# A change to a kernel

A Trainium2 kernel in Tile. Each change is traced through the code before it is run; then its result is given, and at the end why.

## The inputs

From the reference program:

~~~python
kernel_name = 'mk_conv_preact_d4_conv_nhwc128_9ff2d5'
~~~

The reference program's inputs, by name, type and shape:

~~~text
x: float32 [1, 256, 256, 128]
L0_conv_ln_gamma: float32 [128]
L0_conv_ln_beta: float32 [128]
L0_conv_Wq: float32 [128, 128]
L0_conv_Wk: float32 [128, 128]
L0_conv_Wv: float32 [128, 128]
L0_conv_Wb: float32 [128, 4]
L0_conv_Wg: float32 [128, 128]
L0_conv_Wout: float32 [128, 128]
L1_conv_w_in: float32 [512, 128]
L1_conv_conv_w: float32 [256, 1, 3, 3]
L1_conv_conv_b: float32 [256]
L1_conv_x_proj_w: float32 [4, 40, 256]
L1_conv_dt_w: float32 [4, 256, 8]
L1_conv_dt_b: float32 [4, 256]
L1_conv_A_logs: float32 [1024, 16]
L1_conv_Ds: float32 [1024]
L1_conv_ln_w: float32 [256]
L1_conv_ln_b: float32 [256]
L1_conv_w_out: float32 [128, 256]
L2_conv_fw0: float32 [128, 128, 32, 2]
L2_conv_fw1: float32 [128, 128, 32, 2]
L2_conv_w1: float32 [128, 512]
L2_conv_b1: float32 [512]
L2_conv_w2: float32 [512, 128]
L2_conv_b2: float32 [128]
L3_conv_Wf: float32 [128, 128]
L3_conv_bf: float32 [128]
L3_conv_Wi: float32 [128, 128]
L3_conv_bi: float32 [128]
L3_conv_Wd: float32 [128, 128]
L3_conv_bd: float32 [128]
L3_conv_A_real: float32 [64, 7, 7]
L3_conv_A_imag: float32 [64, 7, 7]
L3_conv_B_real: float32 [64, 7, 7]
L3_conv_B_imag: float32 [64, 7, 7]
~~~

## The kernel

This version passes the check below. Parts that the changes do not touch are left out, as marked.

~~~python
from contextlib import ExitStack
import numpy as np
import concourse.bacc as bacc
import concourse.bass as bass
import concourse.tile as tile
from concourse import mybir
from concourse.bass_utils import run_bass_kernel_spmd
F32 = mybir.dt.float32
AF = mybir.ActivationFunctionType
ALU = mybir.AluOpType
AX = mybir.AxisListType
PSUM = bass.MemoryType.PSUM
DRAM = bass.MemoryType.DRAM
P = 128
S = 256
NPOS = S * S
CH = 512
NCH = NPOS // CH
GN_EPS = 1e-5
LN_EPS = 1e-5
EXP_LN = "natural_log_exp_and_others"
class Ctx:
    def __init__(self, tc, t, pool):
        self.tc, self.nc, self.t = tc, tc.nc, t
        nc = self.nc
        self.ident = load(nc, pool, t["c_ident"], "ident")
        self.avg128 = load(nc, pool, t["c_avg128"], "avg128")
        self.gavg = load(nc, pool, t["c_gavg"], "gavg")
        self.ones = pool.tile([P, P], F32, name="ones")
        nc.vector.memset(self.ones, 1.0)
        self.eps = pool.tile([P, 1], F32, name="eps")
        nc.vector.memset(self.eps, 1e-5)
        self.stats = [pool.tile([P, NCH, 6], F32, name=f"stats{i}") for i in range(2)]
        self.pool = pool
def load(nc, pool, src, name):
    to = pool.tile(list(src.shape), F32, name=name)
    nc.sync.dma_start(to, src)
    return to
def group_norm_coef(c, stats, name):
    nc = c.nc
    ab = c.pool.tile([P, 2], F32, name=f"ab_{name}")
    with c.tc.tile_pool(name=f"gn_{name}", bufs=1) as sb, c.tc.tile_pool(
        name=f"gnp_{name}", bufs=1, space=PSUM
    ) as ps:
        mv = sb.tile([P, 2], F32, name="gn_mv")
        nc.vector.bn_aggr(mv, stats)
        mean = ps.tile([P, 1], F32, name="gn_mean")
        nc.tensor.matmul(mean, c.gavg, mv[:, 0:1], start=True, stop=True)
        off = sb.tile([P, 1], F32, name="gn_off")
        nc.vector.tensor_tensor(off, mv[:, 0:1], mean, ALU.subtract)
        part = sb.tile([P, 1], F32, name="gn_part")
        nc.vector.scalar_tensor_tensor(part, off, off, mv[:, 1:2], ALU.mult, ALU.add)
        var = ps.tile([P, 1], F32, name="gn_var")
        nc.tensor.matmul(var, c.gavg, part, start=True, stop=True)
        sd = sb.tile([P, 1], F32, name="gn_sd")
        nc.scalar.activation(sd, var, AF.Sqrt, bias=c.eps)
# ... lines 57 to 59 left out
def stream_stats(c, x, stats):
    with c.tc.tile_pool(name="xs", bufs=4) as sb:
        for b in range(NPOS // 2048):
            xt = sb.tile([P, 2048], F32, name="xs_t")
            c.nc.sync.dma_start(xt, x[:, bass.ts(b, 2048)])
            for j in range(4):
                c.nc.vector.bn_stats(stats[:, 4 * b + j, :], xt[:, bass.ts(j, CH)])
def layer0(c, x, x1, ab, stats):
    tc, nc, t = c.tc, c.nc, c.t
    BL = 2048
    NB = NPOS // BL
    NH = 4
    with ExitStack() as ctx:
        dram = ctx.enter_context(tc.tile_pool(name="l0_dram", bufs=1, space=DRAM))
        wp = ctx.enter_context(tc.tile_pool(name="l0_w", bufs=1))
        zs = dram.tile([P, NPOS], F32, name="l0_z")
        bs = dram.tile([NH, S, S], F32, name="l0_bias")
# ... lines 77 to 81 left out
        with ExitStack() as a:
            io = a.enter_context(tc.tile_pool(name="l0a_io", bufs=3))
            wk = a.enter_context(tc.tile_pool(name="l0a_wk", bufs=2))
            ps = a.enter_context(tc.tile_pool(name="l0a_ps", bufs=2, space=PSUM))
            for b in range(NB):
                sl = bass.ts(b, BL)
                xt = io.tile([P, BL], F32, name="l0a_x")
                nc.sync.dma_start(xt, x[:, sl])
                nc.vector.tensor_scalar(xt, xt, ab[:, 0:1], ab[:, 1:2], ALU.mult, ALU.add)
                d = wk.tile([P, BL], F32, name="l0a_d")
                var = ps.tile([P, CH], F32, name="l0a_var")
                for j in range(4):
                    cs = bass.ts(j, CH)
                    dp = ps.tile([P, CH], F32, name="l0a_dp")
                    nc.tensor.matmul(dp, cent, xt[:, cs], start=True, stop=True)
                    nc.vector.tensor_copy(d[:, cs], dp)
                    sq = wk.tile([P, CH], F32, name="l0a_sq")
# ... lines 99 to 102 left out
                rs = wk.tile([P, CH], F32, name="l0a_rs")
                nc.scalar.activation(rs, var, AF.Sqrt, bias=c.eps)
                nc.vector.reciprocal(rs, rs)
                bias = wk.tile([NH, BL], F32, name="l0a_bias")
                for j in range(4):
                    cs = bass.ts(j, CH)
                    r = slice(32 * j, 32 * j + 1)
                    bc = ps.tile([P, CH], F32, name="l0a_bc")
# ... lines 111 to 113 left out
                    bp = ps.tile([NH, CH], F32, name="l0a_bp")
# ... lines 115 to 118 left out
        with ExitStack() as a:
            one = a.enter_context(tc.tile_pool(name="l0b_one", bufs=1))
            io = a.enter_context(tc.tile_pool(name="l0b_io", bufs=2))
            wk = a.enter_context(tc.tile_pool(name="l0b_wk", bufs=2))
            ps_s = a.enter_context(tc.tile_pool(name="l0b_s", bufs=1, space=PSUM))
            ps_1 = a.enter_context(tc.tile_pool(name="l0b_1", bufs=1, space=PSUM))
            bias = one.tile([P, NH, 2, S], F32, name="l0b_bias")
# ... lines 126 to 129 left out
            for b in range(NB):
                sl = bass.ts(b, BL)
                z = io.tile([P, BL], F32, name="l0b_z")
                nc.sync.dma_start(z, zs[:, sl])
                xt = io.tile([P, BL], F32, name="l0b_x")
                nc.sync.dma_start(xt, x[:, sl])
                q = wk.tile([P, BL], F32, name="l0b_q")
                k = wk.tile([P, BL], F32, name="l0b_k")
                g = wk.tile([P, BL], F32, name="l0b_g")
                v = wk.tile([P, 16, P], F32, name="l0b_v")
                for j in range(4):
                    cs = bass.ts(j, CH)
                    mm = ps_1.tile([P, CH], F32, name="l0b_mm")
                    nc.tensor.matmul(mm, w["g"], z[:, cs], start=True, stop=True)
                    nc.scalar.activation(g[:, cs], mm, AF.Sigmoid)
                for j in range(4):
                    cs = bass.ts(j, CH)
                    mm = ps_1.tile([P, CH], F32, name="l0b_mm")
                    nc.tensor.matmul(mm, w["q"], z[:, cs], start=True, stop=True)
                    nc.scalar.activation(q[:, cs], mm, AF.Copy, scale=float(1.0 / np.sqrt(32)))
                    mm = ps_1.tile([P, CH], F32, name="l0b_mm")
                    nc.tensor.matmul(mm, w["k"], z[:, cs], start=True, stop=True)
                    nc.vector.tensor_copy(k[:, cs], mm)
                    mm = ps_1.tile([P, 4, P], F32, name="l0b_mm")
# ... lines 154 to 158 left out
                for r in range(8):
                    rows = bass.ts(r, S)
                    if r % 2 == 0:
                        gated = wk.tile([P, CH], F32, name="l0b_gated")
                    sc = ps_s.tile([P, NH, 2, S], F32, name="l0b_sc")
# ... lines 164 to 173 left out
                    e = wk.tile([P, 2 * NH, S], F32, name="l0b_e")
# ... lines 175 to 177 left out
                    top = wk.tile([P, 2 * NH], F32, name="l0b_top")
                    nc.vector.tensor_reduce(top, e, AX.X, ALU.max, negate=True)
                    den = wk.tile([P, 2 * NH], F32, name="l0b_den")
# ... lines 181 to 188 left out
                    op = ps_1.tile([P, S], F32, name="l0b_op")
                    at = []
                    for kt in range(2):
                        tp = ps_1.tile([P, NH, 2, P], F32, name="l0b_tp")
# ... lines 193 to 197 left out
                        ts_ = wk.tile([P, NH, S], F32, name=f"l0b_at{kt}")
# ... lines 199 to 210 left out
                    if r % 2 == 1:
                        j = r // 2
                        cs = bass.ts(j, CH)
                        mm = ps_1.tile([P, CH], F32, name="l0b_mm")
# ... lines 215 to 218 left out
def conv_block(c, x1, ab, xc, xct):
    tc, nc, t = c.tc, c.nc, c.t
    R = 32
    with ExitStack() as a:
        one = a.enter_context(tc.tile_pool(name="l1a_one", bufs=1))
        xp_ = a.enter_context(tc.tile_pool(name="l1a_x", bufs=1))
        wk = a.enter_context(tc.tile_pool(name="l1a_wk", bufs=2))
        ps = a.enter_context(tc.tile_pool(name="l1a_ps", bufs=4, space=PSUM))
        win = one.tile([P, 256], F32, name="l1a_win")
        nc.sync.dma_start(win, t["l1_win"][:, 0:256])
        taps = one.tile([P, 9, 256], F32, name="l1a_taps")
# ... lines 230 to 232 left out
        for b in range(S // R):
            h0 = b * R
            lo, hi = max(h0 - 1, 0), min(h0 + R + 1, S)
            xp = xp_.tile([P, R + 2, S + 2], F32, name="l1a_xp")
# ... lines 237 to 242 left out
            nc.sync.dma_start(inner, x1[:, lo * S : hi * S].rearrange("p (h w) -> p h w", w=S))
            nc.vector.tensor_scalar(inner, inner, ab[:, 0:1], ab[:, 1:2], ALU.mult, ALU.add)
            for dh in range(2):
                ds_ = slice(dh * P, dh * P + P)
                o = wk.tile([P, R, S], F32, name="l1a_o")
                for r in range(0, R, 2):
                    mm = ps.tile([P, 2, S], F32, name="l1a_mm")
                    for tap in range(9):
# ... lines 251 to 257 left out
                        )
                    nc.scalar.activation(o[:, r : r + 2], mm, AF.Silu, bias=cb[:, dh : dh + 1])
                nc.sync.dma_start(xc[ds_, h0 * S : (h0 + R) * S], o.rearrange("p h w -> p (h w)"))
                ot = wk.tile([P, S, R], F32, name="l1a_ot")
                nc.gpsimd.tensor_copy(ot, o.rearrange("p h w -> p w h"))
                nc.sync.dma_start(
                    xct[ds_].rearrange("p (w h) -> p w h", h=S)[:, :, h0 : h0 + R], ot
                )
def scan_pass(c, k, src, prev, dst, w):
    tc, nc = c.tc, c.nc
    rev = k >= 2
    BL = 1024
    NB = src.shape[1] // BL
    NJ = BL // CH
    G = 4
    with ExitStack() as a:
        st = a.enter_context(tc.tile_pool(name=f"l1b_st{k}", bufs=1))
        io = a.enter_context(tc.tile_pool(name=f"l1b_io{k}", bufs=2))
        bcp = a.enter_context(tc.tile_pool(name=f"l1b_bc{k}", bufs=3))
        wk = a.enter_context(tc.tile_pool(name=f"l1b_wk{k}", bufs=2))
        dram = a.enter_context(tc.tile_pool(name=f"l1b_dr{k}", bufs=3, space=DRAM))
        ps2 = a.enter_context(tc.tile_pool(name=f"l1b_p2{k}", bufs=2, space=PSUM))
        ps1 = a.enter_context(tc.tile_pool(name=f"l1b_p1{k}", bufs=1, space=PSUM))
        state = st.tile([P, 2, 16], F32, name="l1b_state")
        nc.vector.memset(state, 0.0)
        for b in range(NB - 1, -1, -1) if rev else range(NB):
            sl = bass.ts(b, BL)
            xc = io.tile([P, 2, BL], F32, name="l1b_xc")
            nc.sync.dma_start(xc, src[:, sl].rearrange("(h p) t -> p h t", p=P))
            yo = io.tile([P, 2, BL], F32, name="l1b_yo")
            if rev:
                nc.sync.dma_start(yo, prev[:, sl].rearrange("(h p) t -> p h t", p=P))
            xd = io.tile([40, BL], F32, name="l1b_xd")
            for j in range(NJ):
                cs = bass.ts(j, CH)
                mm = ps2.tile([P, CH], F32, name="l1b_mm")
                for dh in range(2):
                    nc.tensor.matmul(
                        mm[:40], w["xproj"][:, dh, k, :], xc[:, dh, cs], start=dh == 0, stop=dh == 1
                    )
                nc.scalar.copy(xd[:, cs], mm[:40])
            bc = dram.tile([32, BL], F32, name="l1b_bc")
            nc.sync.dma_start(bc, xd[8:40])
            for j in range(NJ - 1, -1, -1) if rev else range(NJ):
                cs = bass.ts(j, CH)
                delta, du, y = [], [], []
                for dh in range(2):
                    mm = ps2.tile([P, CH], F32, name="l1b_mm")
                    nc.tensor.matmul(
                        mm, w["dt"][:, k, dh * P : dh * P + P], xd[0:8, cs], start=True, stop=True
                    )
                    big = wk.tile([P, CH], F32, name="l1b_big")
                    tail = wk.tile([P, CH], F32, name="l1b_tail")
                    dtb = w["dtb"][:, k, dh : dh + 1]
                    nc.scalar.activation(tail, mm, AF.Abs, bias=dtb)
                    nc.scalar.activation(big, mm, AF.Relu, bias=dtb)
                    nc.scalar.activation(tail, tail, AF.Exp, scale=-1.0)
                    nc.scalar.activation(tail, tail, AF.Ln, bias=1.0)
                    dl = wk.tile([P, CH], F32, name=f"l1b_dl{dh}")
                    nc.gpsimd.tensor_tensor(dl, big, tail, ALU.add)
                    u = ps1.tile([P, CH], F32, name=f"l1b_du{dh}")
                    nc.vector.tensor_tensor(u, dl, xc[:, dh, cs], ALU.mult)
                    yp = ps1.tile([P, CH], F32, name=f"l1b_y{dh}")
                    if rev:
                        nc.tensor.matmul(yp, c.ident, yo[:, dh, cs], start=True, stop=False)
                    else:
                        nc.tensor.matmul(yp, w["dsum"][:, k, dh], xc[:, dh, cs], start=True, stop=False)
                    delta.append(dl)
                    du.append(u)
                    y.append(yp)
                for n0 in range(0, 16, G):
                    bb = bcp.tile([P, G, CH], F32, name="l1b_bb")
                    nc.sync.dma_start(bb, bc[n0 : n0 + G, cs][None].to_broadcast([P, G, CH]))
                    cc = bcp.tile([P, G, CH], F32, name="l1b_cc")
                    nc.sync.dma_start(cc, bc[16 + n0 : 16 + n0 + G, cs][None].to_broadcast([P, G, CH]))
                    for dh in range(2):
                        db = wk.tile([P, G, CH], F32, name="l1b_db", bufs=3)
                        nc.vector.tensor_tensor(
                            db, bb, du[dh][:, None, :].to_broadcast([P, G, CH]), ALU.mult
                        )
                        h = wk.tile([P, G, CH], F32, name="l1b_h", bufs=3)
                        for i in range(G):
                            n = n0 + i
                            da = ps2.tile([P, CH], F32, name="l1b_da")
                            nc.scalar.activation(da, delta[dh], AF.Exp, scale=w["A"][:, k, dh, n : n + 1])
                            h_, a_, d_ = h[:, i], da[:, :], db[:, i]
                            if rev:
                                h_, a_, d_ = h_[:, ::-1], a_[:, ::-1], d_[:, ::-1]
                            nc.vector.tensor_tensor_scan(
                                h_, a_, d_, state[:, dh, n : n + 1], ALU.mult, ALU.add
                            )
                        nc.scalar.copy(state[:, dh, n0 : n0 + G], h[:, :, 0 if rev else CH - 1])
                        hc = wk.tile([P, G, CH], F32, name="l1b_hc")
                        nc.gpsimd.tensor_tensor(hc, h, cc, ALU.mult)
                        for i in range(G):
                            nc.tensor.matmul(
                                y[dh], c.ident, hc[:, i], start=False, stop=n0 + i == 15
                            )
                for dh in range(2):
                    nc.scalar.copy(yo[:, dh, cs], y[dh])
            nc.sync.dma_start(dst[:, sl].rearrange("(h p) t -> p h t", p=P), yo)
def scan_weights(c, pool):
    nc, t = c.nc, c.t
    w = {
        "xproj": load(nc, pool, t["l1_xproj"], "l1_xproj"),
        "dt": load(nc, pool, t["l1_dtw"], "l1_dtw"),
        "dtb": load(nc, pool, t["l1_dtb"], "l1_dtb"),
        "A": load(nc, pool, t["l1_alog"], "l1_A"),
    }
    nc.scalar.activation(w["A"], w["A"], AF.Exp)
    nc.vector.tensor_scalar(w["A"], w["A"], -1.0, None, ALU.mult)
    ds_ = load(nc, pool, t["l1_ds"], "l1_ds")
    both = pool.tile([P, 2, 2], F32, name="l1_both")
    nc.vector.tensor_tensor(both, ds_[:, 0:2], ds_[:, 2:4], ALU.add)
    w["dsum"] = pool.tile([P, 2, 2, P], F32, name="l1_dsum")
    for k in range(2):
        for dh in range(2):
            nc.vector.tensor_scalar(w["dsum"][:, k, dh], c.ident, both[:, k, dh : dh + 1], None, ALU.mult)
    return w
def scan_end(c, x1, ab, y02, y13, x2p, stats):
    tc, nc, t = c.tc, c.nc, c.t
    R, BL = 32, 2048
    with ExitStack() as a:
        one = a.enter_context(tc.tile_pool(name="l1c_one", bufs=1))
        big = a.enter_context(tc.tile_pool(name="l1c_big", bufs=3))
        io = a.enter_context(tc.tile_pool(name="l1c_io", bufs=2))
        wk = a.enter_context(tc.tile_pool(name="l1c_wk", bufs=2))
        ps2 = a.enter_context(tc.tile_pool(name="l1c_p2", bufs=2, space=PSUM))
        ps1 = a.enter_context(tc.tile_pool(name="l1c_p1", bufs=1, space=PSUM))
        wz = one.tile([P, 256], F32, name="l1c_wz")
        nc.sync.dma_start(wz, t["l1_win"][:, 256:512])
        wo = load(nc, one, t["l1_wout"], "l1c_wo")
        lnw = load(nc, one, t["l1_lnw"], "l1c_lnw")
        lnb = load(nc, one, t["l1_lnb"], "l1c_lnb")
        avg = load(nc, one, t["c_avg256"], "l1c_avg")
        for hb in range(S // R):
            yt = []
            for dh in range(2):
                ytd = big.tile([P, S, R], F32, name="l1c_yt")
# ... lines 397 to 401 left out
            for rb in range(R // 8):
                b = hb * (R // 8) + rb
                sl = bass.ts(b, BL)
                y = io.tile([P, 2, BL], F32, name="l1c_y")
                nc.sync.dma_start(y, y02[:, sl].rearrange("(h p) t -> p h t", p=P))
                xt = io.tile([P, BL], F32, name="l1c_x")
                nc.sync.dma_start(xt, x1[:, sl])
                xn = wk.tile([P, BL], F32, name="l1c_xn", bufs=1)
                nc.vector.tensor_scalar(xn, xt, ab[:, 0:1], ab[:, 1:2], ALU.mult, ALU.add)
                sz = wk.tile([P, 2, BL], F32, name="l1c_sz", bufs=1)
                for dh in range(2):
# ... lines 413 to 416 left out
                    for j in range(4):
                        mm = ps2.tile([P, CH], F32, name="l1c_mm")
# ... lines 419 to 422 left out
                var = ps1.tile([P, CH], F32, name="l1c_var")
                for j in range(4):
                    cs = bass.ts(j, CH)
                    mean = ps1.tile([P, CH], F32, name="l1c_mean")
                    for dh in range(2):
                        nc.tensor.matmul(mean, avg, y[:, dh, cs], start=dh == 0, stop=dh == 1)
                    for dh in range(2):
                        nc.vector.tensor_tensor(y[:, dh, cs], y[:, dh, cs], mean, ALU.subtract)
                        sq = wk.tile([P, CH], F32, name="l1c_sq")
# ... lines 432 to 435 left out
                rs = wk.tile([P, CH], F32, name="l1c_rs")
                nc.scalar.activation(rs, var, AF.Sqrt, bias=c.eps)
                nc.vector.reciprocal(rs, rs)
                for j in range(4):
                    cs = bass.ts(j, CH)
                    r = slice(32 * j, 32 * j + 1)
                    bc = ps1.tile([P, CH], F32, name="l1c_bc")
                    nc.tensor.matmul(bc, c.ones[r], rs[r], start=True, stop=True)
                    out = ps1.tile([P, CH], F32, name="l1c_out")
                    for dh in range(2):
                        yc = y[:, dh, cs]
                        nc.vector.tensor_tensor(yc, yc, bc, ALU.mult)
                        nc.scalar.activation(
                            yc, yc, AF.Identity, scale=lnw[:, dh : dh + 1], bias=lnb[:, dh : dh + 1]
                        )
                        nc.gpsimd.tensor_tensor(yc, yc, sz[:, dh, cs], ALU.mult)
                        nc.tensor.matmul(out, wo[:, dh], yc, start=dh == 0, stop=dh == 1)
                    x2 = wk.tile([P, CH], F32, name="l1c_x2")
                    nc.vector.tensor_tensor(x2, out, xt[:, cs], ALU.add)
                    nc.vector.bn_stats(stats[:, 4 * b + j, :], x2)
                    tp = ps2.tile([P, 4, P], F32, name="l1c_tp")
                    for i in range(4):
                        nc.tensor.transpose(tp[:, i], x2[:, bass.ts(i, P)], c.ident)
                    xo = wk.tile([P, 4, P], F32, name="l1c_xo")
                    nc.scalar.copy(xo, tp)
                    nc.sync.dma_start(
                        x2p[bass.ds(b * BL + j * CH, CH)].rearrange("(i p) c -> p i c", p=P), xo
                    )
def layer1(c, x1, x2p, ab, stats):
    tc = c.tc
    with ExitStack() as ctx:
        dram = ctx.enter_context(tc.tile_pool(name="l1_dram", bufs=1, space=DRAM))
        xc = dram.tile([256, NPOS], F32, name="l1_xc")
        xct = dram.tile([256, NPOS], F32, name="l1_xct")
        y = [dram.tile([256, NPOS], F32, name=f"l1_y{k}") for k in range(4)]
        conv_block(c, x1, ab, xc, xct)
        with tc.tile_pool(name="l1_w", bufs=1) as wp:
            tc.keep_in_program_order(c.nc.scalar.preload_act_table_set(EXP_LN))
            w = scan_weights(c, wp)
            for k in (0, 2, 1, 3):
                scan_pass(c, k, (xc, xct)[k % 2], y[k % 2], y[k], w)
        scan_end(c, x1, ab, y[2], y[3], x2p, stats)
def spectral_axis(c, axis, x2p, ab, fwd, wt, ys):
    tc, nc = c.tc, c.nc
    n = f"l2{'yx'[axis]}"
    with ExitStack() as a:
        one = a.enter_context(tc.tile_pool(name=f"{n}_one", bufs=1))
        io = a.enter_context(tc.tile_pool(name=f"{n}_io", bufs=3))
        wk = a.enter_context(tc.tile_pool(name=f"{n}_wk", bufs=2))
        ps = a.enter_context(tc.tile_pool(name=f"{n}_ps", bufs=3, space=PSUM))
        xf = one.tile([P, 64, S], F32, name="l2_xf")
        for b in range(S // 8):
            xt = io.tile([P, 2, 8, P], F32, name="l2_xt")
            if axis == 0:
                for nt in range(2):
                    nc.sync.dma_start(
                        xt[:, nt], x2p.rearrange("(m n p) c -> n p m c", n=2, p=P)[nt, :, bass.ts(b, 8)]
                    )
            else:
                nc.sync.dma_start(
                    xt, x2p.rearrange("(m p n) c -> p m n c", p=P, n=S)[:, :, bass.ts(b, 8)]
                )
            mm = ps.tile([P, 8, 64], F32, name="l2_mm")
            for i in range(8):
                for nt in range(2):
                    nc.tensor.matmul(mm[:, i], xt[:, nt, i], fwd[:, nt], start=nt == 0, stop=nt == 1)
            nc.vector.tensor_scalar(
                xf[:, :, bass.ts(b, 8)], mm.rearrange("p i f -> p f i"), ab[:, 0:1], None, ALU.mult
            )
        dc = one.tile([P, 1], F32, name="l2_dc")
        nc.vector.tensor_scalar(dc, ab[:, 1:2], float(np.sqrt(S)), None, ALU.mult)
        nc.vector.tensor_scalar(xf[:, 0], xf[:, 0], dc, None, ALU.add)
        for g in range(4):
            w4 = wk.tile([P, 8, 4, P], F32, name="l2_w4")
            src = wt[:, bass.ts(g, 8)]
            nc.sync.dma_start(w4[:, :, 0:2], src)
            nc.vector.tensor_scalar(w4[:, :, 2], w4[:, :, 1], -1.0, None, ALU.mult)
            nc.gpsimd.tensor_copy(w4[:, :, 3], w4[:, :, 0])
            yo = [wk.tile([P, 8, 2, P], F32, name=f"l2_yo{mt}") for mt in range(2)]
            for i in range(8):
                f = 2 * (8 * g + i)
                for mt in range(2):
                    mm = ps.tile([P, 2, P], F32, name="l2_mx")
                    for part in range(2):
                        nc.tensor.matmul(
                            mm,
                            xf[:, f + part, bass.ts(mt, P)],
                            w4[:, i, 2 * part : 2 * part + 2],
                            start=part == 0,
                            stop=part == 1,
                        )
                    nc.scalar.copy(yo[mt][:, i], mm)
            for mt in range(2):
                nc.sync.dma_start(
                    ys[bass.ts(mt, P), bass.ts(g, 16)], yo[mt].rearrange("p f r o -> p (f r) o")
                )
def layer2(c, x2p, x3, ab, stats):
    tc, nc, t = c.tc, c.nc, c.t
    with ExitStack() as ctx:
        dram = ctx.enter_context(tc.tile_pool(name="l2_dram", bufs=1, space=DRAM))
        one = ctx.enter_context(tc.tile_pool(name="l2_one", bufs=1))
        ys = [dram.tile([S, 64, P], F32, name=f"l2_ys{i}") for i in range(2)]
        xx = dram.tile([S, S, P], F32, name="l2_xx")
# ... lines 539 to 545 left out
        with ExitStack() as a:
            io = a.enter_context(tc.tile_pool(name="l2i_io", bufs=3))
            ps = a.enter_context(tc.tile_pool(name="l2i_ps", bufs=4, space=PSUM))
            for b in range(S // 16):
                yt = io.tile([64, 16, P], F32, name="l2i_y")
                nc.sync.dma_start(yt, ys[1][bass.ts(b, 16)].rearrange("n f o -> f n o"))
                for mt in range(2):
                    o = io.tile([P, 16, P], F32, name="l2i_o")
                    for g in range(4):
                        mm = ps.tile([P, 4, P], F32, name="l2i_mm")
# ... lines 556 to 564 left out
        with ExitStack() as a:
            io = a.enter_context(tc.tile_pool(name="l2f_io", bufs=2))
            wk = a.enter_context(tc.tile_pool(name="l2f_wk", bufs=2))
            ps = a.enter_context(tc.tile_pool(name="l2f_ps", bufs=2, space=PSUM))
            for b in range(S // 8):
                yt = io.tile([64, 8, P], F32, name="l2f_y")
                nc.sync.dma_start(yt, ys[0][bass.ts(b, 8)].rearrange("m f o -> f m o"))
                xv = io.tile([P, 16, P], F32, name="l2f_xx")
# ... lines 573 to 575 left out
                xt = io.tile([P, 16, P], F32, name="l2f_x")
                nc.sync.dma_start(xt, x2p.rearrange("(i p) c -> p i c", p=P)[:, bass.ts(b, 16)])
                xo = io.tile([P, 2048], F32, name="l2f_xo")
                for j in range(4):
                    hp = ps.tile([P, CH], F32, name="l2f_hp")
# ... lines 581 to 592 left out
                    hs = wk.tile([P, CH], F32, name="l2f_hs")
                    nc.vector.tensor_copy(hs, hp)
                    act = wk.tile([P, 4, CH], F32, name="l2f_act")
                    for q in range(4):
                        fp = ps.tile([P, CH], F32, name="l2f_fp")
# ... lines 598 to 602 left out
                    op = ps.tile([P, CH], F32, name="l2f_op")
# ... lines 604 to 613 left out
def kernel_spectra(c, dram_t):
    tc, nc, t = c.tc, c.nc, c.t
    with ExitStack() as a:
        one = a.enter_context(tc.tile_pool(name="l3k_one", bufs=1))
        wk = a.enter_context(tc.tile_pool(name="l3k_wk", bufs=2))
        ps = a.enter_context(tc.tile_pool(name="l3k_ps", bufs=2, space=PSUM))
# ... lines 620 to 622 left out
        for ut in range(2):
            us = bass.ts(ut, P)
            o = wk.tile([P, 2, 7, 2, 2, 64], F32, name="l3k_o")
            for q0, nq in ((0, 4), (4, 3)):
                qs = slice(q0, q0 + nq)
                re = ps.tile([P, nq, 2, 64], F32, name="l3k_re")
                nc.tensor.matmul(re, phase[:, 0, us], kr[:, qs], start=True, stop=False)
                nc.tensor.matmul(re, phase[:, 1, us], ki[:, qs], start=False, stop=True)
                im = ps.tile([P, nq, 2, 64], F32, name="l3k_im")
# ... lines 632 to 641 left out
def layer3(c, x3, out, ab):
    tc, nc, t = c.tc, c.nc, c.t
    NT = 8
    BL = NT * P
    with ExitStack() as a:
        dram = a.enter_context(tc.tile_pool(name="l3_dram", bufs=1, space=DRAM))
        one = a.enter_context(tc.tile_pool(name="l3_one", bufs=1))
        spec = dram.tile([S, 14, 256], F32, name="l3_spec")
        kernel_spectra(c, spec)
        io = a.enter_context(tc.tile_pool(name="l3_io", bufs=2))
        wk = a.enter_context(tc.tile_pool(name="l3_wk", bufs=2))
        tmp = a.enter_context(tc.tile_pool(name="l3_tmp", bufs=1))
        ps_g = a.enter_context(tc.tile_pool(name="l3_pg", bufs=3, space=PSUM))
        ps_s = a.enter_context(tc.tile_pool(name="l3_ps", bufs=2, space=PSUM))
        ps_r = a.enter_context(tc.tile_pool(name="l3_pr", bufs=1, space=PSUM))
        wall = one.tile([P, 4, P], F32, name="l3_wall")
        ball = one.tile([1, 3, P], F32, name="l3_ball")
# ... lines 659 to 664 left out
        tiny = one.tile([P, 1], F32, name="l3_tiny")
        nc.vector.memset(tiny, 1e-8)
        def swapped(m):
            return m[:, :, ::-1]
        for b in range(NPOS // BL):
            sl = bass.ts(b, BL)
            xt = io.tile([P, BL], F32, name="l3_x")
            nc.sync.dma_start(xt, x3[:, sl])
            tu = io.tile([14, 4, 256], F32, name="l3_tu")
            nc.sync.dma_start(tu, spec[bass.ts(b, 4)].rearrange("u r f -> r u f"))
            xn = wk.tile([P, BL], F32, name="l3_xn")
            nc.vector.tensor_scalar(xn, xt, ab[:, 0:1], ab[:, 1:2], ALU.mult, ALU.add)
            sp = wk.tile([P, NT, 4, 64], F32, name="l3_sp")
            fi = wk.tile([P, NT, 4, 64], F32, name="l3_fi")
            dx = wk.tile([P, NT, 4, 64], F32, name="l3_dx")
            for i in range(NT):
                if i % 2 == 0:
                    sps = ps_s.tile([P, 2, 256], F32, name="l3_sps")
# ... lines 683 to 689 left out
            amp = wk.tile([P, NT, 2, 64], F32, name="l3_amp")
            nc.scalar.activation(amp, sp[:, :, 0:2], AF.Square)
            mag = tmp.tile([P, NT, 64], F32, name="l3_mag")
            nc.gpsimd.tensor_tensor(mag, amp[:, :, 0], amp[:, :, 1], ALU.add)
            nc.scalar.activation(mag, mag, AF.Sqrt, bias=tiny)
            sg = tmp.tile([P, NT, 64], F32, name="l3_sg")
            nc.scalar.activation(sg, mag, AF.Sigmoid)
            for i in range(NT):
                gp = ps_g.tile([P, 8, 64], F32, name="l3_gp")
# ... lines 699 to 706 left out
            aa = wk.tile(full, F32, name="l3_aa")
            nc.gpsimd.tensor_tensor(aa, sp[:, :, 0:2], sg[:, :, None].to_broadcast(full), ALU.mult)
            tc.keep_in_program_order(nc.scalar.preload_act_table_set(EXP_LN))
            tail = wk.tile(full, F32, name="l3_tail")
# ... lines 711 to 713 left out
            gi = wk.tile(full, F32, name="l3_gi")
# ... lines 715 to 717 left out
            v = wk.tile(full, F32, name="l3_v")
            u = wk.tile(full, F32, name="l3_u")
# ... lines 720 to 724 left out
            p = wk.tile(full, F32, name="l3_p")
            q = wk.tile(full, F32, name="l3_q")
# ... lines 727 to 731 left out
            for step in range(4):
                m1 = wk.tile(full, F32, name="l3_m1")
                m2 = wk.tile(full, F32, name="l3_m2")
# ... lines 735 to 738 left out
                if step < 3:
                    tr = tmp.tile(half, F32, name="l3_tr")
                    qq = tmp.tile(half, F32, name="l3_qq")
                    nc.gpsimd.tensor_tensor(tr, p[:, :, 0], p[:, :, 1], ALU.add)
                    nc.gpsimd.tensor_tensor(qq, q[:, :, 0], q[:, :, 1], ALU.mult)
                    p2 = wk.tile(full, F32, name="l3_p")
                    q2 = wk.tile(full, F32, name="l3_q")
# ... lines 746 to 749 left out
            o = io.tile([P, NT, P], F32, name="l3_o")
            for g in range(NT // 4):
                rp = ps_r.tile([P, 4, P], F32, name="l3_rp")
# ... lines 753 to 761 left out
def program(tc, t, out):
    with ExitStack() as ctx:
        pool = ctx.enter_context(tc.tile_pool(name="shared", bufs=1))
        dram = ctx.enter_context(tc.tile_pool(name="dram", bufs=1, space=DRAM))
        c = Ctx(tc, t, pool)
        x1 = dram.tile([P, NPOS], F32, name="x1")
        x2p = dram.tile([NPOS, P], F32, name="x2p")
        x3 = dram.tile([P, NPOS], F32, name="x3")
# ... lines 770 to 773 left out
        layer3(c, x3, out, group_norm_coef(c, c.stats[1], "3"))
def constants():
    eye = np.eye(P)
    k = np.arange(32)
# ... lines 778 to 784 left out
    got = {
# ... lines 786 to 792 left out
        "c_phase_h": np.stack([np.cos(ph), np.sin(ph), -np.sin(ph)], 1),
        "c_phase_w": np.concatenate([np.cos(ph), np.sin(ph)], 0),
    }
    return {n: np.ascontiguousarray(v, dtype=np.float32) for n, v in got.items()}
def laid_out(i):
    l0 = {n: i[f"L0_conv_{n}"] for n in ("ln_gamma", "ln_beta", "Wq", "Wk", "Wv", "Wb", "Wg", "Wout")}
    l1 = {
        n: i[f"L1_conv_{n}"]
        for n in (
            "w_in", "conv_w", "conv_b", "x_proj_w", "dt_w", "dt_b", "A_logs", "Ds", "ln_w", "ln_b", "w_out"
        )
    }
# ... lines 805 to 809 left out
    got = {
        "x": i["x"].reshape(NPOS, P).T,
        "l0_gamma": l0["ln_gamma"].reshape(P, 1),
        "l0_beta": l0["ln_beta"].reshape(P, 1),
        "l0_wq": l0["Wq"],
        "l0_wk": l0["Wk"],
# ... lines 816 to 818 left out
        "l0_wb": l0["Wb"],
        "l1_win": l1["w_in"].T,
        "l1_conv": l1["conv_w"].reshape(256, 9).T,
        "l1_convb": l1["conv_b"].reshape(2, P).T,
        "l1_xproj": l1["x_proj_w"].transpose(2, 0, 1).reshape(2, P, 4, 40).transpose(1, 0, 2, 3),
        "l1_dtw": l1["dt_w"].transpose(2, 0, 1),
        "l1_dtb": l1["dt_b"].reshape(4, 2, P).transpose(2, 0, 1),
        "l1_alog": l1["A_logs"].reshape(4, 2, P, 16).transpose(2, 0, 1, 3),
        "l1_ds": l1["Ds"].reshape(4, 2, P).transpose(2, 0, 1),
        "l1_lnw": l1["ln_w"].reshape(2, P).T,
        "l1_lnb": l1["ln_b"].reshape(2, P).T,
        "l1_wout": l1["w_out"].T.reshape(2, P, P).transpose(1, 0, 2),
        "l2_fw0": l2["fw0"].transpose(0, 2, 3, 1),
        "l2_fw1": l2["fw1"].transpose(0, 2, 3, 1),
        "l2_w1": l2["w1"],
        "l2_b1": l2["b1"].reshape(4, P).T,
        "l2_w2": l2["w2"].reshape(4, P, P).transpose(1, 0, 2),
        "l2_b2": l2["b2"].reshape(P, 1),
        "l3_kr": np.stack([l3["A_real"], l3["B_real"]]).transpose(2, 3, 0, 1),
        "l3_ki": np.stack([l3["A_imag"], l3["B_imag"]]).transpose(2, 3, 0, 1),
    }
    for n in "fid":
        got[f"l3_w{n}"] = l3[f"W{n}"]
        got[f"l3_b{n}"] = l3[f"b{n}"].reshape(1, P)
    return {n: np.ascontiguousarray(v) for n, v in got.items()}
def kernel(**inputs):
    arrays = {**laid_out({n: np.asarray(v) for n, v in inputs.items()}), **constants()}
    nc = bacc.Bacc("TRN2", target_bir_lowering=False, num_devices=1)
    t = {
        n: nc.dram_tensor(f"in_{n}", a.shape, mybir.dt.from_np(a.dtype), kind="ExternalInput").ap()
        for n, a in arrays.items()
    }
    out = nc.dram_tensor("out", (NPOS, P), F32, kind="ExternalOutput").ap()
    with tile.TileContext(nc) as tc:
        program(tc, t, out)
    r = run_bass_kernel_spmd(nc, [{f"in_{n}": a for n, a in arrays.items()}], core_ids=[0])
    return r.results[0]["out"].reshape(1, S, S, P)
~~~

## The check

Each version is built for the chip and then run in the instruction-level simulator with its race detector on. The run must end, and the outputs must be finite and agree with the reference within bounds. A version can fail by a data race, a semaphore race, a deadlock, NaN or inf, wrong values, a read of memory that it has not written, or a refusal by the build. The simulator fills memory that was never written with NaN and refuses most reads of bytes that still belong to an earlier tile. Tile gives a tile its slot at its first write; tiles of one tag take their slots in the order in which the code first writes them, while other ready work may be reordered; a deadlock over slots is found when the kernel is built.

## Change 1, to the kernel above

~~~diff
--- before.py
+++ after.py
@@ -263,105 +263,238 @@
                 nc.sync.dma_start(
                     xct[ds_].rearrange("p (w h) -> p w h", h=S)[:, :, h0 : h0 + R], ot
                 )
-def scan_pass(c, k, src, prev, dst, w):
+def scan_stream(c, xc2, y, w):
     tc, nc = c.tc, c.nc
-    rev = k >= 2
-    BL = 1024
-    NB = src.shape[1] // BL
-    NJ = BL // CH
-    G = 4
+    G, BL, NG = 4, 1024, 8
+    on_pool = (2, 4, 6)
+    chunks = []
+    for k in range(4):
+        order = range(NCH - 1, -1, -1) if k >= 2 else range(NCH)
+        chunks += [(k, i) for i in order]
+    N = len(chunks)
     with ExitStack() as a:
-        st = a.enter_context(tc.tile_pool(name=f"l1b_st{k}", bufs=1))
-        io = a.enter_context(tc.tile_pool(name=f"l1b_io{k}", bufs=2))
-        bcp = a.enter_context(tc.tile_pool(name=f"l1b_bc{k}", bufs=3))
-        wk = a.enter_context(tc.tile_pool(name=f"l1b_wk{k}", bufs=2))
-        dram = a.enter_context(tc.tile_pool(name=f"l1b_dr{k}", bufs=3, space=DRAM))
-        ps2 = a.enter_context(tc.tile_pool(name=f"l1b_p2{k}", bufs=2, space=PSUM))
-        ps1 = a.enter_context(tc.tile_pool(name=f"l1b_p1{k}", bufs=1, space=PSUM))
-        state = st.tile([P, 2, 16], F32, name="l1b_state")
-        nc.vector.memset(state, 0.0)
-        for b in range(NB - 1, -1, -1) if rev else range(NB):
-            sl = bass.ts(b, BL)
+        st = a.enter_context(tc.tile_pool(name="l1b_st", bufs=1))
+        io = a.enter_context(tc.tile_pool(name="l1b_io", bufs=2))
+        bcp = a.enter_context(tc.tile_pool(name="l1b_bc", bufs=3))
+        wk = a.enter_context(tc.tile_pool(name="l1b_wk", bufs=2))
+        dram = a.enter_context(tc.tile_pool(name="l1b_dr", bufs=4, space=DRAM))
+        ps2 = a.enter_context(tc.tile_pool(name="l1b_p2", bufs=2, space=PSUM))
+        ps1 = a.enter_context(tc.tile_pool(name="l1b_p1", bufs=1, space=PSUM))
+        states = [st.tile([P, 2, 16], F32, name=f"l1b_state{k}") for k in range(4)]
+        xds = [st.tile([64, CH], F32, name=f"l1b_xd{i}") for i in range(3)]
+        for s in states:
+            nc.vector.memset(s, 0.0)
+        for xd in xds:
+            nc.vector.memset(xd[32:64], 1.0)
+        ys = [ps1.tile([P, CH], F32, name=f"l1b_y{dh}") for dh in range(2)]
+        dus = [ps1.tile([P, CH], F32, name=f"l1b_du{dh}") for dh in range(2)]
+        blocks, bcs, bbs, ccs, mms, tails, dls, dbs, hs, hcs = ({} for _ in range(10))
+        def cols(ch):
+            return bass.ds(chunks[ch][1] * CH % BL, CH)
+        def load_block(ch):
+            if ch >= N:
+                return
+            k, i = chunks[ch]
+            sl = bass.ts(i * CH // BL, BL)
             xc = io.tile([P, 2, BL], F32, name="l1b_xc")
-            nc.sync.dma_start(xc, src[:, sl].rearrange("(h p) t -> p h t", p=P))
+            nc.sync.dma_start(xc, xc2[k % 2][:, sl].rearrange("(h p) t -> p h t", p=P))
             yo = io.tile([P, 2, BL], F32, name="l1b_yo")
-            if rev:
-                nc.sync.dma_start(yo, prev[:, sl].rearrange("(h p) t -> p h t", p=P))
-            xd = io.tile([40, BL], F32, name="l1b_xd")
-            for j in range(NJ):
-                cs = bass.ts(j, CH)
-                mm = ps2.tile([P, CH], F32, name="l1b_mm")
-                for dh in range(2):
-                    nc.tensor.matmul(
-                        mm[:40], w["xproj"][:, dh, k, :], xc[:, dh, cs], start=dh == 0, stop=dh == 1
-                    )
-                nc.scalar.copy(xd[:, cs], mm[:40])
-            bc = dram.tile([32, BL], F32, name="l1b_bc")
+            if k >= 2:
+                nc.sync.dma_start(yo, y[k - 2][:, sl].rearrange("(h p) t -> p h t", p=P))
+            blocks[ch] = blocks[ch + 1] = (xc, yo)
+        def xproj(ch):
+            if ch >= N:
+                return
+            k = chunks[ch][0]
+            mm = mms[ch, "x"] = ps2.tile([P, CH], F32, name="l1b_mm")
+            for dh in range(2):
+                nc.tensor.matmul(
+                    mm[:40],
+                    w["xproj"][:, dh, k, :],
+                    blocks[ch][0][:, dh, cols(ch)],
+                    start=dh == 0,
+                    stop=dh == 1,
+                )
+        def xd_copy(ch):
+            if ch >= N:
+                return
+            xd = xds[ch % 3]
+            nc.scalar.copy(xd[:40], mms.pop((ch, "x"))[:40])
+            bc = bcs[ch] = dram.tile([32, CH], F32, name="l1b_bc")
             nc.sync.dma_start(bc, xd[8:40])
-            for j in range(NJ - 1, -1, -1) if rev else range(NJ):
-                cs = bass.ts(j, CH)
-                delta, du, y = [], [], []
-                for dh in range(2):
-                    mm = ps2.tile([P, CH], F32, name="l1b_mm")
-                    nc.tensor.matmul(
-                        mm, w["dt"][:, k, dh * P : dh * P + P], xd[0:8, cs], start=True, stop=True
-                    )
-                    big = wk.tile([P, CH], F32, name="l1b_big")
-                    tail = wk.tile([P, CH], F32, name="l1b_tail")
-                    dtb = w["dtb"][:, k, dh : dh + 1]
-                    nc.scalar.activation(tail, mm, AF.Abs, bias=dtb)
-                    nc.scalar.activation(big, mm, AF.Relu, bias=dtb)
-                    nc.scalar.activation(tail, tail, AF.Exp, scale=-1.0)
-                    nc.scalar.activation(tail, tail, AF.Ln, bias=1.0)
-                    dl = wk.tile([P, CH], F32, name=f"l1b_dl{dh}")
-                    nc.gpsimd.tensor_tensor(dl, big, tail, ALU.add)
-                    u = ps1.tile([P, CH], F32, name=f"l1b_du{dh}")
-                    nc.vector.tensor_tensor(u, dl, xc[:, dh, cs], ALU.mult)
-                    yp = ps1.tile([P, CH], F32, name=f"l1b_y{dh}")
-                    if rev:
-                        nc.tensor.matmul(yp, c.ident, yo[:, dh, cs], start=True, stop=False)
-                    else:
-                        nc.tensor.matmul(yp, w["dsum"][:, k, dh], xc[:, dh, cs], start=True, stop=False)
-                    delta.append(dl)
-                    du.append(u)
-                    y.append(yp)
-                for n0 in range(0, 16, G):
-                    bb = bcp.tile([P, G, CH], F32, name="l1b_bb")
-                    nc.sync.dma_start(bb, bc[n0 : n0 + G, cs][None].to_broadcast([P, G, CH]))
-                    cc = bcp.tile([P, G, CH], F32, name="l1b_cc")
-                    nc.sync.dma_start(cc, bc[16 + n0 : 16 + n0 + G, cs][None].to_broadcast([P, G, CH]))
-                    for dh in range(2):
-                        db = wk.tile([P, G, CH], F32, name="l1b_db", bufs=3)
-                        nc.vector.tensor_tensor(
-                            db, bb, du[dh][:, None, :].to_broadcast([P, G, CH]), ALU.mult
-                        )
-                        h = wk.tile([P, G, CH], F32, name="l1b_h", bufs=3)
-                        for i in range(G):
-                            n = n0 + i
-                            da = ps2.tile([P, CH], F32, name="l1b_da")
-                            nc.scalar.activation(da, delta[dh], AF.Exp, scale=w["A"][:, k, dh, n : n + 1])
-                            h_, a_, d_ = h[:, i], da[:, :], db[:, i]
-                            if rev:
-                                h_, a_, d_ = h_[:, ::-1], a_[:, ::-1], d_[:, ::-1]
-                            nc.vector.tensor_tensor_scan(
-                                h_, a_, d_, state[:, dh, n : n + 1], ALU.mult, ALU.add
-                            )
-                        nc.scalar.copy(state[:, dh, n0 : n0 + G], h[:, :, 0 if rev else CH - 1])
-                        hc = wk.tile([P, G, CH], F32, name="l1b_hc")
-                        nc.gpsimd.tensor_tensor(hc, h, cc, ALU.mult)
-                        for i in range(G):
-                            nc.tensor.matmul(
-                                y[dh], c.ident, hc[:, i], start=False, stop=n0 + i == 15
-                            )
-                for dh in range(2):
-                    nc.scalar.copy(yo[:, dh, cs], y[dh])
-            nc.sync.dma_start(dst[:, sl].rearrange("(h p) t -> p h t", p=P), yo)
+        def load_b(m):
+            if m < 4 * N:
+                n0 = m % 4 * G
+                bb = bbs[m] = bcp.tile([P, G, CH], F32, name="l1b_bb")
+                nc.sync.dma_start(bb, bcs[m // 4][n0 : n0 + G][None].to_broadcast([P, G, CH]))
+        def load_c(m):
+            if m < 4 * N:
+                n0 = 16 + m % 4 * G
+                cc = ccs[m] = bcp.tile([P, G, CH], F32, name="l1b_cc")
+                nc.sync.dma_start(cc, bcs[m // 4][n0 : n0 + G][None].to_broadcast([P, G, CH]))
+        def dt(ch, dh):
+            if ch >= N:
+                return
+            mm = mms[ch, dh] = ps2.tile([P, CH], F32, name="l1b_mm")
+            nc.tensor.matmul(
+                mm,
+                w["dt"][:, chunks[ch][0], dh * P : dh * P + P],
+                xds[ch % 3][0:41],
+                start=True,
+                stop=True,
+            )
+        def softplus(ch, dh, part):
+            if ch >= N:
+                return
+            if part == 0:
+                tails[ch, dh] = wk.tile([P, CH], F32, name="l1b_tail")
+                nc.scalar.activation(tails[ch, dh], mms[ch, dh], AF.Abs)
+            elif part == 1:
+                nc.scalar.activation(tails[ch, dh], tails[ch, dh], AF.Exp, scale=-1.0)
+            else:
+                nc.scalar.activation(tails[ch, dh], tails[ch, dh], AF.Ln, bias=1.0)
+        def delta(ch, dh):
+            if ch >= N:
+                return
+            dl = dls[ch, dh] = wk.tile([P, CH], F32, name=f"l1b_dl{dh}")
+            nc.vector.scalar_tensor_tensor(
+                dl, mms.pop((ch, dh)), 0.0, tails.pop((ch, dh)), ALU.max, ALU.add
+            )
+            nc.vector.tensor_tensor(dus[dh], dl, blocks[ch][0][:, dh, cols(ch)], ALU.mult)
+        def du_copy(ch):
+            if ch >= N:
+                return
+            dls[ch, "du"] = wk.tile([P, CH], F32, name="l1b_dus")
+            nc.scalar.copy(dls[ch, "du"], dus[0])
+        def b_product(g):
+            ch, j = divmod(g, NG)
+            if ch >= N:
+                return
+            dh = j % 2
+            db = dbs[g] = wk.tile([P, G, CH], F32, name="l1b_db", bufs=4)
+            if j in on_pool:
+                eng, du = nc.gpsimd, dls[ch, "du"]
+            else:
+                eng, du = nc.vector, dus[dh]
+            eng.tensor_tensor(db, bbs[g // 2], du[:, None, :].to_broadcast([P, G, CH]), ALU.mult)
+        def scans(g, extras):
+            ch, j = divmod(g, NG)
+            k, dh, n0, rev = chunks[ch][0], j % 2, j // 2 * G, chunks[ch][0] >= 2
+            db = dbs.pop(g)
+            h = hs[g] = wk.tile([P, G, CH], F32, name="l1b_h", bufs=3)
+            for i in range(G):
+                n = n0 + i
+                da = ps2.tile([P, CH], F32, name="l1b_da")
+                nc.scalar.activation(da, dls[ch, dh], AF.Exp, scale=w["A"][:, k, dh, n : n + 1])
+                h_, a_, d_ = h[:, i], da[:, :], db[:, i]
+                if rev:
+                    h_, a_, d_ = h_[:, ::-1], a_[:, ::-1], d_[:, ::-1]
+                nc.vector.tensor_tensor_scan(
+                    h_, a_, d_, states[k][:, dh, n : n + 1], ALU.mult, ALU.add
+                )
+                if i % 2 == 1:
+                    if i == 1 and g:
+                        keep_state(g - 1)
+                    for extra in extras[i // 2]:
+                        extra()
+        def keep_state(g):
+            ch, j = divmod(g, NG)
+            k, dh, n0 = chunks[ch][0], j % 2, j // 2 * G
+            nc.scalar.copy(states[k][:, dh, n0 : n0 + G], hs[g][:, :, 0 if k >= 2 else CH - 1])
+        def c_product(g):
+            hc = hcs[g] = wk.tile([P, G, CH], F32, name="l1b_hc")
+            nc.gpsimd.tensor_tensor(hc, hs[g], ccs[g // 2], ALU.mult)
+            hs.pop(g - 1, None)
+        def y_start(ch, dh):
+            k = chunks[ch][0]
+            xc, yo = blocks[ch]
+            if k >= 2:
+                nc.tensor.matmul(ys[dh], c.ident, yo[:, dh, cols(ch)], start=True, stop=False)
+            else:
+                nc.tensor.matmul(
+                    ys[dh], w["dsum"][:, k, dh], xc[:, dh, cols(ch)], start=True, stop=False
+                )
+        def sums(g):
+            ch, j = divmod(g, NG)
+            if j < 2:
+                y_start(ch, j)
+            hc = hcs.pop(g)
+            for i in range(G):
+                nc.tensor.matmul(
+                    ys[j % 2], c.ident, hc[:, i], start=False, stop=j // 2 * G + i == 15
+                )
+        def y_out(ch, dh):
+            if ch < 0:
+                return
+            k, i = chunks[ch]
+            yo = blocks[ch][1]
+            nc.scalar.copy(yo[:, dh, cols(ch)], ys[dh])
+            if dh == 1 and ch % 2 == 1:
+                sl = bass.ts(i * CH // BL, BL)
+                nc.sync.dma_start(y[k][:, sl].rearrange("(h p) t -> p h t", p=P), yo)
+        a.enter_context(tc.manual_schedule())
+        load_block(0)
+        for ch in range(2):
+            xproj(ch)
+            xd_copy(ch)
+        for m in range(3):
+            load_b(m)
+            load_c(m)
+        for dh in range(2):
+            dt(0, dh)
+            for part in range(3):
+                softplus(0, dh, part)
+            delta(0, dh)
+        du_copy(0)
+        for g in range(3):
+            b_product(g)
+        load_b(3)
+        for ch in range(N):
+            for s in range(NG):
+                g = NG * ch + s
+                nxt = ch + 1
+                if s == 0:
+                    dt(nxt, 0)
+                    dt(nxt, 1)
+                if s == 3 and ch % 2 == 0:
+                    load_block(ch + 2)
+                b_product(g + 3)
+                extras = [[], []]
+                if s == 1:
+                    extras = [[lambda: y_out(ch - 1, 0)], [lambda: softplus(nxt, 0, 0)]]
+                if s == 2:
+                    extras = [[lambda: y_out(ch - 1, 1)], [lambda: softplus(nxt, 0, 1)]]
+                if s == 3:
+                    extras = [[lambda: softplus(nxt, 0, 2)], [lambda: softplus(nxt, 1, 0)]]
+                if s == 4:
+                    extras = [[lambda: softplus(nxt, 1, 1)], [lambda: softplus(nxt, 1, 2)]]
+                if s == 5:
+                    extras = [[lambda: du_copy(nxt)], []]
+                if s == 6:
+                    extras = [[lambda: xd_copy(ch + 2)], []]
+                scans(g, extras)
+                if s == 3:
+                    delta(nxt, 0)
+                if s == 4:
+                    delta(nxt, 1)
+                if s == 5:
+                    xproj(ch + 2)
+                if g >= 2:
+                    sums(g - 2)
+                c_product(g)
+                if s % 2 == 1:
+                    load_b(g // 2 + 4)
+                    load_c(g // 2 + 3)
+        keep = N * NG
+        sums(keep - 2)
+        y_out(N - 1, 0)
+        sums(keep - 1)
+        y_out(N - 1, 1)
 def scan_weights(c, pool):
     nc, t = c.nc, c.t
     w = {
         "xproj": load(nc, pool, t["l1_xproj"], "l1_xproj"),
         "dt": load(nc, pool, t["l1_dtw"], "l1_dtw"),
-        "dtb": load(nc, pool, t["l1_dtb"], "l1_dtb"),
         "A": load(nc, pool, t["l1_alog"], "l1_A"),
     }
     nc.scalar.activation(w["A"], w["A"], AF.Exp)
@@ -472,8 +605,7 @@
         with tc.tile_pool(name="l1_w", bufs=1) as wp:
             tc.keep_in_program_order(c.nc.scalar.preload_act_table_set(EXP_LN))
             w = scan_weights(c, wp)
-            for k in (0, 2, 1, 3):
-                scan_pass(c, k, (xc, xct)[k % 2], y[k % 2], y[k], w)
+            scan_stream(c, (xc, xct), y, w)
         scan_end(c, x1, ab, y[2], y[3], x2p, stats)
 def spectral_axis(c, axis, x2p, ab, fwd, wt, ys):
     tc, nc = c.tc, c.nc
@@ -821,8 +953,9 @@
         "l1_conv": l1["conv_w"].reshape(256, 9).T,
         "l1_convb": l1["conv_b"].reshape(2, P).T,
         "l1_xproj": l1["x_proj_w"].transpose(2, 0, 1).reshape(2, P, 4, 40).transpose(1, 0, 2, 3),
-        "l1_dtw": l1["dt_w"].transpose(2, 0, 1),
-        "l1_dtb": l1["dt_b"].reshape(4, 2, P).transpose(2, 0, 1),
+        "l1_dtw": np.concatenate(
+            [l1["dt_w"].transpose(2, 0, 1), np.zeros((32, 4, 256), np.float32), l1["dt_b"][None]]
+        ),
         "l1_alog": l1["A_logs"].reshape(4, 2, P, 16).transpose(2, 0, 1, 3),
         "l1_ds": l1["Ds"].reshape(4, 2, P).transpose(2, 0, 1),
         "l1_lnw": l1["ln_w"].reshape(2, P).T,
~~~

### Trace

1. The hunks in order.
- `scan_pass` becomes `scan_stream`: one stream of 512 chunks. Tags: l1b_xc/yo (2), bb/cc (3), tail, dl0/1, dus, hc (2), db (4), h (3), DRAM bc (4). PSUM: mm and da (2 each), y0, y1, du0, du1. It runs under `tc.manual_schedule()`.
- `scan_weights` drops `dtb`.
- `layer1` makes one call in place of four.
- `laid_out`: `l1_dtw` grows to 41 rows and `l1_dtb` goes.

Lines of `layer1`, `laid_out` and `program` are partly left out; nothing below rests on them.

2. Space. PSUM is 2+2+1+1+1+1 = 8 banks, as many as exist. In SBUF, st takes about 6.6 KiB, io 32, bcp 48, and wk 4+8+4+32+24+16 = 88, about 175 KiB. The printed shared and weight tiles add about 17, giving about 192 of the 208 usable KiB (the Trainium skill's SBUF page). It fits.

3. Does the folded bias have a written operand? `xd[32:64]` is set to 1.0 and `xd[:40]` is overwritten by the copy, so `xds[...][0:41]` is rows 0–7 dt, 8–39 B and C, row 40 one. The weights are 8 rows of dt_w, 32 of zeros and one dt_b: 41 rows of [4, 256]. The zero rows meet finite numbers, and the product is dt plus bias. The memset starts at partition 32 and the matmul at 0. `xds[ch % 3]` for ch+2 replaces ch-1, whose `dt` ran in chunk ch-2. Closed.

4. Softplus. `ALU.max` with 0.0, then `ALU.add` of the tail, gives relu(x) + ln(1+exp(-|x|)). One input is PSUM and one SBUF, within VectorE's one-PSUM-input rule on the Trainium skill's PSUM page. GpSimd gets `dls[ch, "du"]`, an SBUF copy, for j = 2, 4, 6, and never touches PSUM.

5. Program order could block on a slot whose last reader comes later. Tag mm: the prologue drains each tile. At s=0 two `dt` outputs fill both slots; `delta(nxt,0)` frees one at s=3 and `delta(nxt,1)` the other at s=4. `xproj(ch+2)` at s=5 takes one and `xd_copy` drains it at s=6, before the next s=0. Closed. Tails: written at s=1 and s=3, freed by the deltas at s=3 and s=4.

6. db, h, hc. At step g the live db tiles are g..g+3, exactly 4, with g-1 already scanned. h(g) replaces h(g-3), whose `keep_state` ran in g-2 and `c_product` in g-3. `sums(g-2)` is issued before `c_product(g)`, so hc with 2 slots is free. `hs.pop(g-1)` comes after `keep_state(g-1)`. For g=0, `keep_state` is skipped and the pop has a default.

7. bb and cc. The prologue loads m=0..2, products 0..2 use m=0,0,1, then `load_b(3)` replaces m=0. At g=1, `load_b(4)` replaces m=1, read by products 2 and 3; products through 4 are issued by then. At g=1, `load_c(3)` replaces cc 0, read by c_products 0 and 1, both issued. Middle, g=8ch+7: `load_b(4ch+7)` uses `bcs[ch+1]`, written at s=6 of ch-1. `load_c(4ch+6)` uses the same one. At the end `m < 4 * N` stops the loads. When `xd_copy(ch+2)` writes a new DRAM bc, that of ch-2 is past use.

8. Are `dus` overwritten early? `delta(nxt,0)` writes dus[0] after the scans of s=3. Its readers for ch are product j=0 (issued at s=5 of ch-1) and `du_copy(ch)` (same step), so the old value is spent. New readers: j=0 at s=5 and the copy at s=5; j=2 on GpSimd follows at s=7. dus[1] is written after s=4, where product j=7 was issued before the scans; the next reader is j=1 at s=6. dl with two slots holds ch and nxt, and dus copies likewise.

9. The y accumulators. The last dh=0 sum of ch-1 (j=6) is issued at s=0 of ch, `y_out(ch-1,0)` at s=1, and `y_start(ch,0)` with start=True at s=2. For dh=1 these are s=1, s=2 and s=3. Each accumulator has its own bank, so no other start clears its bits. `stop` falls at j=6 and j=7 with i=3. After the loop `sums(keep-2)`, `y_out(511,0)`, `sums(keep-1)` and `y_out(511,1)` finish the last block, and ch=511 is odd so it is stored.

10. Blocks. Each k has 128 chunks, so pairs never cross a direction; reversed, 127 and 126 share block 63. `load_block(ch+2)` at s=3 replaces block ch-2: xc last read by `y_start(ch-1,1)` at s=3 of ch-1, yo last read by the store at s=2 of ch. `xproj(ch+2)` comes at s=5, after the load.

11. The change from k=1 to k=2. yo(256) is first written by its load at ch=254, s=3, before yo(254), first written by `y_out(254,0)` at ch=255, s=1. Does that exhaust two slots? yo(250) and yo(252) are both stored by ch=254, s=2, so both slots are free for 256 and 254. yo(258) loads at ch=256, s=3, after yo(254) is stored at s=2. With slots taken from a free pool this holds; a strict rotation would have pointed at yo(256), still live. Tile allocates from the free pool, so it closes. y[0] was complete by ch=128; y[1] is stored at ch=256, and k=3 loads it from ch=382.

12. Recurrence. A state column is read at group g and next at g+8; `keep_state(g)` is issued in g+1. Each k has its own zeroed state. Reversed scans keep column 0, as h is written reversed. `dsum` still covers k=0 and 1 with Ds[k]+Ds[k+2], and the passes for k=2 and 3 add the earlier y through `c.ident`. Results reach y[2] and y[3], which `scan_end` reads.

13. Cross-engine orders on tiles and DRAM tiles are tracked by Tile. All printed waits point backwards in one program order, so no cycle appears. The lambdas run inside the same iteration, so `ch` and `nxt` are current.

14. No fault was found. The riskiest point is the yo slot order at the direction change, closed by the store in `y_out(ch-1, 1)` at s=2 preceding `load_block(ch + 2)` at s=3. The forecast is a pass.

Verdict before the run: it passes the check (chance of passing: 83 in 100).

### Result

The version passed the check. It also gave the right result on a Trainium2 chip.

## Why change 1 passed

A near version deadlocked:

~~~text
DeadlockException: Deadlock detected!
Tile l1b_yo_79993 (needed by I-79994, InstDMACopy from kernel.py::303) is waiting for a slot of tag 'l1b_yo' (without tag= or offset=, a tile's tag is its name) of pool 'l1b_io' (bufs=2); all of that tag's slots are held by l1b_yo_79096, l1b_yo_79544.
Tile l1b_da_80116 (needed by I-80117, InstActivation from kernel.py::388) is waiting for a slot of tag 'l1b_da' (without tag= or offset=, a tile's tag is its name) of pool 'l1b_p2' (bufs=2); all of that tag's slots are held by l1b_da_80108, l1b_da_80111.
If the tiles on a line above must be live at the same time, raise bufs= for their tag or give some of them another tag.
[cut]
~~~

From that version to this one:

~~~diff
--- before.py
+++ after.py
@@ -449,4 +449,5 @@
         for g in range(3):
             b_product(g)
+        load_b(3)
         for ch in range(N):
             for s in range(NG):
@@ -456,6 +457,6 @@
                     dt(nxt, 0)
                     dt(nxt, 1)
-                    if ch % 2 == 0:
-                        load_block(ch + 2)
+                if s == 3 and ch % 2 == 0:
+                    load_block(ch + 2)
                 b_product(g + 3)
                 extras = [[], []]
@@ -483,6 +484,5 @@
                 c_product(g)
                 if s % 2 == 1:
-                    load_b(g // 2 + 3)
-                if s % 2 == 1:
+                    load_b(g // 2 + 4)
                     load_c(g // 2 + 3)
         keep = N * NG
~~~

The riskiest place is the two-slot tag `l1b_yo` after the change to reversed passes. `yo(256)` is loaded at ch=254, while `yo(254)` is first written by `y_out` at ch=255. At ch=256 both hold the slots, and `yo(258)` needs one. `yo(254)` is released only by the store in `y_out(ch - 1, 1)` at s=2. The line `if s == 3 and ch % 2 == 0:` puts `load_block(ch + 2)` after that store.

The near version called `load_block` at s=0, ahead of the store in the kept order, and both are `nc.sync` DMAs: the load waits for a slot that only the later store frees. The message shows this: `l1b_yo_79993` waits, with both slots held by `l1b_yo_79096` and `l1b_yo_79544`, likely `yo(254)` and `yo(256)`. The `l1b_da` line is likely a consequence: `bb` loads queue behind the blocked load, VectorE stalls on a product, and no scan frees `da`.

The deciding rule is that, where only an instruction on the same engine can free a slot, that release must come earlier in the engine's kept order than the write that needs the slot; it follows from the code and is confirmed by the message. The earlier `load_b` is prefetch depth and not needed to break the cycle; that combination was not run.

The trace in hindsight. The forecast was right. Steps 10 and 11 decided it: the store at s=2 precedes the load at s=3, and step 14 names that line. Step 11's "after yo(254) is stored at s=2" is exactly what the near version violates. Step 2's "st takes about 6.6 KiB" is false: 512 + 6144 = 6656 bytes, 6.5 KiB; the total near 175 KiB stands. The other SBUF and PSUM slot counts recount correctly, among them four `db` tiles and three `h` tiles, and so does `bcs[ch+1]` for `load_b(4ch+7)`. The result bears out step 11's claim of a free pool rather than strict rotation, and step 13's claim that no cycle appears. Step 2's "about 17" is also high: the printed shared and weight tiles come to about 16 KiB, taking `avg128` as 128 by 128 like `ident`, so the sum is near 190 KiB and still fits. That total covers only printed tiles, since `laid_out` and `program` were partly left out. Step 1 is wrong to name `layer1` among the functions partly left out: it is printed in full.

To carry over. When a hand-ordered software pipeline prefetches into a two-slot tag, check at the switch between modes that the store releasing the older tile is issued before the prefetch that needs its slot, above all when both are DMAs on one queue.
